# A change to a kernel

A Trainium2 kernel in raw Bass. Each change is traced through the code before it is run; then its result is given, and at the end why.

## The inputs

The reference program's inputs, by name, type and shape:

~~~text
L0_attn_x: float32 [4, 2048, 256]
L0_attn_sin: float32 [1369, 16]
L0_attn_cos: float32 [1369, 16]
L0_attn_w_qkv: float32 [256, 768]
L0_attn_b_qkv: float32 [768]
L0_attn_w_proj: float32 [256, 256]
L0_attn_b_proj: float32 [256]
L0_ffn_w_gate: float32 [704, 256]
L0_ffn_w_up: float32 [704, 256]
L0_ffn_w_down: float32 [256, 704]
~~~

## The kernel

This version passes the check below. Parts that the changes do not touch are left out, as marked.

~~~python
from contextlib import ExitStack
import concourse.bass as bass
from concourse import mybir
F32 = mybir.dt.float32
BF16 = mybir.dt.bfloat16
F32R = mybir.dt.float32r
I32 = mybir.dt.int32
ALU = mybir.AluOpType
ACT = mybir.ActivationFunctionType
AX = mybir.AxisListType
P = 128
B, N, C = 4, 2048, 256
H, DH = 16, 16
HALF = DH // 2
G = B * H
ROPE = 1369
PRE = N - ROPE
FF = 704
FH = FF // 2
BLK = 16
CT = C // P
CHUNK = 512
CHUNKS = N // CHUNK
NCH = B * CHUNKS
KT = N // P
TILES = B * KT
SCALE = 0.25
EPS = 1e-5
PARTS = 2
STACK = 3 * DH
MROWS = 3
ROWS = MROWS + STACK
SROW = 64
UNROLL = 4
FK = [(0, 128), (128, 128), (256, FH - 256)]
FULL, LESS = (0, 1, 3, 4), (2, 5)
BELOW = 1.0 + 2.0 ** -22
ROUND = 1.5 * 2.0 ** 22
EXPONENT = 0x7F800000
POWER_BITS, TO_LARGE = 0x40800000, 0x0B200000
STEADY = 1.25 * 2.0 ** 22
TILES_S = KT * CHUNKS
PAIRS = TILES_S // 2
S_BANKS, T_BANKS, O_BANK = 4, 3, 7
W_STEPS = (0, 3, 5)
AHEAD = 20
M_AFTER = 51
HALF_AFTER = (1, 3)
O_AFTER = 3
X_JOBS = B * N // CHUNK
JOBS = X_JOBS + B * CT * CHUNKS
JOB_BUFS = 3
JOB_AT = list(range(X_JOBS)) + [H * (b + 1) + 4 + j for b in range(B - 1) for j in range(CT * CHUNKS)]
FIRST_LATE = len(JOB_AT)
LATE_FROM = 6
LATE_STORE = 10
LONG = 5
VAR_STEPS = 6
LN_STEPS = 5
class Turn:
    def __init__(self, eng, i):
        self.eng, self.i, self.products = eng, i, {}
    def __mul__(self, k):
        if k not in self.products:
            self.products[k] = self.eng.snap(self.i * k)
        return self.products[k]
class At:
    def __init__(self, i, c):
        self.i, self.c, self.u = i, c, c % UNROLL
    def times(self, k, plus=0):
        return self.i * (UNROLL * k) + (self.c * k + plus)
    def back(self, steps):
        return At(self.i, self.c - steps)
    def static(self, c):
        return isinstance(self.i, int) and self.c == c
    def quad(self, k, plus=0):
        return self.i * k + (self.c // UNROLL * k + plus)
def wait_after(eng, sem, value):
    if not isinstance(value, int) or value > 0:
        eng.wait_ge(sem, value)
def run_straight(total, stages):
    for s in range(total + max(lag for lag, _ in stages)):
        for lag, fn in stages:
            if 0 <= s - lag < total:
                fn(At(0, s - lag))
def t_place(g, i):
    return 1 + g * (TILES_S + 1) + i + (i > M_AFTER)
def m_place(g):
    return 0 if g == 0 else 1 + (g - 1) * (TILES_S + 1) + M_AFTER + 1
def t_bank(place):
    return S_BANKS + place % T_BANKS
def bank_of_t(g, i):
    return i % O_BANK if g == G - 1 else t_bank(t_place(g, i))
def alone(g, i):
    return g * TILES_S + i + AHEAD >= (G - 1) * TILES_S
def norm_group(n, alone):
    if n.u != 3:
        return None
    if alone:
        return (n.back(-8), slice(4, 8)) if isinstance(n.i, int) and n.c >= TILES - 8 else None
    return n, slice(0, 8 if n.c >= 8 else 4)
def each_head(fn):
    for g in range(G):
        fn(At(0, g))
def layer_kernel(nc, x, xT, sinT, cosT, w_qk, w_v, b_qk, b_v, w_proj, b_proj, w_gate, w_up, w_down, eye, out):
    nc.disable_value_cache = True
    ctx = ExitStack()
    with ctx:
        def sb(name, shape, dt=F32):
            return ctx.enter_context(nc.sbuf_tensor(name, shape, dt))
        def sem(name):
            return ctx.enter_context(nc.semaphore(name))
        qk_dram = nc.dram_tensor("qk_parts", (B, 4, PARTS, 2, 8, HALF, N), F32, kind="Internal").ap()
        qk_heads = qk_dram.rearrange("b (m k) j s h d t -> (b m) k j s h d t", k=2)
        att_dram = nc.dram_tensor("att", (G, DH + 1, N), F32, kind="Internal").ap()
        xb_dram = nc.dram_tensor("x_and_bias", (B * N, C), F32, kind="Internal").ap()
        scaled_dram = nc.dram_tensor("att_scaled", (B, CT, P, N), F32, kind="Internal").ap()
        inv_dram = nc.dram_tensor("inverse_sums", (G, N), F32, kind="Internal").ap()
        ps = ctx.enter_context(nc.psum_tensor("ps", [P, 8, 512], F32))
        ident = sb("ident", [P, P])
        ident16 = sb("ident16", [P, P], BF16)
        v_all = sb("v_all", [P, B * H * KT * DH])
        wgT = sb("wgT", [P, CT, FF])
        wuT = sb("wuT", [P, CT, FF])
        wdT = sb("wdT", [P, 6, C])
        wp = sb("wp", [P, CT, C])
        bp_bc = sb("bp_bc", [P, C])
        ones = sb("ones", [P, KT])
        bv_t = sb("bv_t", [P, CT])[:, :]
        bv_cols = sb("bv_cols", [P, CT, P])
        arena_words = 22240
        arena = sb("arena", [P, arena_words])
        qst = [sb(f"qst{i}", [SROW + ROWS, N], F32R) for i in range(2)]
        kst = [sb(f"kst{i}", [SROW + ROWS, N], F32R) for i in range(2)]
        v_view = v_all[:, :].rearrange("p (b h t d) -> p b h t d", b=B, h=H, t=KT)
        def carve(start=0):
            at = [start]
            def take(words, pattern=None, dt=F32, **dims):
                a = arena[:, at[0]:at[0] + words]
                at[0] += words
                assert at[0] <= arena_words
                if dt != F32:
                    a = a.bitcast(dt)
                return a.rearrange(pattern, **dims) if pattern else a
            return take
        take = carve()
        qx = [take(4 * CHUNK, "p (m t) -> p m t", m=4) for _ in range(3)]
        rot = [take(4 * CHUNK, "p (m t) -> p m t", m=4) for _ in range(2)]
        hi = [take(4 * CHUNK, "p (m t) -> p m t", m=4) for _ in range(2)]
        cos_t = take(N)
        sin_t = take(N)
        m_rows_start = 12 * CHUNK + 8 * CHUNK + 8 * CHUNK + 2 * N
        xt = [take(CT * CHUNK, "p (c t) -> p c t", c=CT) for _ in range(2)]
        wqk = take(CT * 2 * C, "p (c n) -> p c n", c=CT)
        wv = take(CT * C, "p (c n) -> p c n", c=CT)
        bqk = take(4)
        phase_a_end = arena_words - 2 * (2 * KT + 4 * KT)
        WIDTHS = (6 * C, 6 * C, 2 * FF)
# ... lines 159 to 166 left out
        take = carve(phase_a_end)
        mx = [take(KT * 2, "p (q c) -> p q c", c=2) for _ in range(2)]
        nm = [take(KT) for _ in range(2)]
        res = [take(KT) for _ in range(2)]
        mp = [take(MROWS * KT // 2, "p (j q) -> p j q", dt=BF16, q=KT) for _ in range(2)]
        take = carve(m_rows_start)
        m_rows = [take(P)[0:MROWS * KT] for _ in range(2)]
        take = carve()
        pt = [take(N) for _ in range(2)]
        vs = [take(KT * 32, "p (t d) -> p t d", t=KT) for _ in range(2)]
        ost = [take(CHUNK) for _ in range(2)]
        sum_t = [take(KT) for _ in range(4)]
        at_r = [take(CT * P, "p (c t) -> p c t", c=CT) for _ in range(4)]
        jobs = [take(2 * CHUNK) for _ in range(JOB_BUFS)]
        xr_r = [take(C) for _ in range(4)]
        y_r = [take(C) for _ in range(LONG)]
        x1_r = [take(C) for _ in range(LONG)]
        xh_r = [take(C) for _ in range(4)]
        xm_r, xs_r = ([take(C) for _ in range(2)] for _ in range(2))
        xhT_r = [take(C, "p (c t) -> p c t", c=CT) for _ in range(2)]
        y2_r = [take(C) for _ in range(LONG)]
# ... lines 188 to 191 left out
        XB, HB = slice(0, C // BLK), slice(C // BLK, C // BLK + FF // BLK)
# ... lines 193 to 200 left out
        s_in = [sem(f"s_in{i}") for i in range(2)]
        t_in = [sem(f"t_in{i}") for i in range(2)]
        m_in = [sem(f"m_in{i}") for i in range(2)]
        ones_in = sem("ones_in")
        sum_in = [sem(f"sum_in{i}") for i in range(4)]
        job_in = [sem(f"job_in{i}") for i in range(JOB_BUFS)]
        job_out = [sem(f"job_out{i}") for i in range(JOB_BUFS)]
        job_done = sem("job_done")
        c_in = [sem(f"c_in{i}") for i in range(4)]
        parts_out = [sem(f"parts_out{i}") for i in range(2)]
        o_store = [sem(f"o_store{i}") for i in range(2)]
        inv_out = [sem(f"inv_out{i}") for i in range(4)]
        out_st = [sem(f"out_st{i}") for i in range(4)]
        w_pad, filled, w_step, w_quant, prep = (sem(n) for n in ("w_pad", "filled", "w_step", "w_quant", "prep"))
        wt_psum, wt_out, b_const, bias_psum, bias_done = (sem(n) for n in (
            "wt_psum", "wt_out", "b_const", "bias_psum", "bias_done"))
        qk_psum, qk_out, v_psum, v_out = (sem(n) for n in ("qk_psum", "qk_out", "v_psum", "v_out"))
        rot_ready, rotsin, t1_done, qr_done, hi_done, parts_ready = (sem(n) for n in (
            "rot_ready", "rotsin", "t1_done", "qr_done", "hi_done", "parts_ready"))
        s_psum, s_done, neg_max, m_step, m_split = (sem(n) for n in ("s_psum", "s_done", "neg_max", "m_step", "m_split"))
        mt_psum, mt_out, t_psum, p_ready = (sem(n) for n in ("mt_psum", "mt_out", "t_psum", "p_ready"))
        pv_step, v_staged, o_out, inverted = (sem(n) for n in ("pv_step", "v_staged", "o_out", "inverted"))
        proj_psum, y_done, y_step = (sem(n) for n in ("proj_psum", "y_done", "y_step"))
        var_step, root_done, ln_step, x1_done = (sem(n) for n in ("var_step", "root_done", "ln_step", "x1_done"))
        q_max, q_small, x_scaled, h_scaled, x_power, h_power, xq_step = (sem(n) for n in (
            "q_max", "q_small", "x_scaled", "h_scaled", "x_power", "h_power", "xq_step"))
        x_steady, h_steady = (sem(n) for n in ("x_steady", "h_steady"))
        xr_step, xh_done, xhT_psum, xhT_out = (sem(n) for n in ("xr_step", "xh_done", "xhT_psum", "xhT_out"))
        gu_psum, e_done, h_done = (sem(n) for n in ("gu_psum", "e_done", "h_done"))
        hq_step, hr_step, hq_done, hT_psum, hT_out, dn_psum = (sem(n) for n in (
            "hq_step", "hr_step", "hq_done", "hT_psum", "hT_out", "dn_psum"))
        y2_done, y2_step, o_done = (sem(n) for n in ("y2_done", "y2_step", "o_done"))
        wg_n, wu_n = (w.rearrange("p (r c) -> p r c", c=C) for w in w_nat[0:2])
        wd_n = w_nat[2].rearrange("p (r f) -> p r f", f=FF)
        LEFT = FF - 5 * P
        block = ctx.enter_context(nc.Block())
        @block.sync
        def _(sp):
            def load_rows(dst, src, loaded):
                sp.dma_start(dst[:, 0:5, :], src[0:5 * P, :].rearrange("(r p) c -> p r c", p=P)).then_inc(loaded, 16)
                sp.dma_start(dst[0:LEFT, 5, :], src[5 * P:FF, :]).then_inc(loaded, 16)
            def load_x(n):
                wait_after(sp, v_psum, n.times(2, -2))
                sp.dma_start(xt[n.u % 2], xT.rearrange("(c p) t -> p c t", p=P)[:, :, bass.ds(n.times(CHUNK), CHUNK)]
                             ).then_inc(xt_in[n.u % 2], 16)
            sp.dma_start(wqk, w_qk.rearrange("(c p) n -> p c n", p=P)).then_inc(wa_in, 16)
# ... lines 247 to 250 left out
            for tab, src in ((cos_t, cosT), (sin_t, sinT)):
                for s in range(2):
                    sp.dma_start(tab[64 * s:64 * s + 64, PRE:N],
                                 src[HALF * s:HALF * s + HALF, :].unsqueeze(0).broadcast_to([8, HALF, ROPE])
                                 ).then_inc(tab_in, 16)
            load_x(At(0, 1))
# ... lines 257 to 261 left out
            sp.dma_start(bv_t, b_v).then_inc(wp_in, 16)
            def load_rows_of(row, slot, bm, h8, loaded):
                heads = qk_heads[bm]
                q_rows, k_rows = (t[:, :].bitcast(F32) for t in (qst[slot], kst[slot]))
                sp.dma_start(k_rows[row:row + DH, :], heads[1, 0, :, h8]).then_inc(loaded, 16)
                sp.dma_start(k_rows[row + DH:row + 3 * DH, :], heads[1, 0:2, :, h8]).then_inc(loaded, 16)
                sp.dma_start(q_rows[row:row + 2 * DH, :], heads[0, 0:2, :, h8]).then_inc(loaded, 16)
                sp.dma_start(q_rows[row + 2 * DH:row + 3 * DH, :], heads[0, 0, :, h8]).then_inc(loaded, 16)
            def load_s(bm, h8):
                load_rows_of(SROW, h8 % 2, bm, h8, s_in[h8 % 2])
            def load_t(bm, h8):
                load_rows_of(MROWS, h8 % 2, bm, h8, t_in[h8 % 2])
            def store_parts(n):
                sp.wait_ge(parts_ready, n.times(1, 1))
                dst = qk_dram[n.quad(1)].rearrange("m j s h d t -> j (s h d) m t")
                for j, part in enumerate((hi[n.c % 2], qx[n.c % 3])):
                    sp.dma_start(dst[j, :, :, n.u * CHUNK:(n.u + 1) * CHUNK], part).then_inc(parts_out[n.c % 2], 16)
            def load_later_x(n):
                if not n.static(0) and not n.static(1):
                    load_x(n)
            def load_first_stack(n):
                if n.static(NCH - 3):
                    for p in range(2):
                        sp.wait_ge(parts_out[p], 16 * PARTS * CHUNKS // 2)
                    load_s(0, 0)
                    load_t(0, 0)
                    load_s(0, 1)
            run_straight(NCH, [(0, load_later_x), (3, store_parts), (3, load_first_stack)])
            for p in range(2):
                sp.wait_ge(parts_out[p], 16 * PARTS * NCH // 2)
            def load_maxima(g):
                sp.wait_ge(mt_out, g + 1)
                for j in range(MROWS):
                    sp.dma_start(qst[g % 2][j:j + 1, :].bitcast(F32),
                                 m_rows[g % 2][j * KT:(j + 1) * KT, :]).then_inc(m_in[g % 2], 16)
                    if g >= G - 2:
                        sp.dma_start(qst[g % 2][SROW + STACK + j:SROW + STACK + j + 1, :].bitcast(F32),
                                     m_rows[g % 2][j * KT:(j + 1) * KT, :]).then_inc(m_in[g % 2], 16)
            sp.wait_ge(b_const, 1)
# ... lines 301 to 306 left out
            def job_place(j):
                b, rest = divmod(j - X_JOBS, CT * CHUNKS)
                return b, rest // CHUNKS, slice(rest % CHUNKS * CHUNK, rest % CHUNKS * CHUNK + CHUNK)
            def load_job(j):
                buf, loaded = jobs[j % JOB_BUFS], job_in[j % JOB_BUFS]
# ... lines 312 to 319 left out
                b, ct, tokens = job_place(j)
                if j == X_JOBS + b * CT * CHUNKS:
                    for p in range(4):
                        sp.wait_ge(inv_out[p], 16 * (b + 1) * H // 4)
                heads = slice(ct * 8, ct * 8 + 8)
                sp.dma_start(buf[:, 0:CHUNK], att_v[b, heads, 0:DH, tokens]).then_inc(loaded, 16)
                sp.dma_start(buf[:, CHUNK:2 * CHUNK], inv_v[b, heads, tokens].unsqueeze(1).broadcast_to([8, DH, CHUNK])
                             ).then_inc(loaded, 16)
            def store_job(j):
                buf, stored = jobs[j % JOB_BUFS], job_out[j % JOB_BUFS]
                sp.wait_ge(job_done, j + 1)
                if j < X_JOBS:
                    sp.dma_start(xb_dram[j * CHUNK:(j + 1) * CHUNK, :].rearrange("(s p) c -> p s c", p=P),
                                 buf.rearrange("p (s c) -> p s c", c=C)).then_inc(stored, 16)
                else:
                    b, ct, tokens = job_place(j)
                    sp.dma_start(scaled_dram[b, ct, :, tokens], buf[:, 0:CHUNK]).then_inc(stored, 16)
            def head(bm, c):
                g = bm * 8 + c if isinstance(bm, int) else G // 2
                g1, g2, g3, bm_t, bm_s = (k if isinstance(bm, int) else sp.snap(k) for k in (
                    bm * 8 + (c - 1), bm * 8 + (c - 2), bm * 8 + (c - 3), bm + (c + 1) // 8, bm + (c + 2) // 8))
                if g < G - 1:
                    if g >= 1:
                        sp.wait_ge(t_psum, bm * (8 * TILES_S) + c * TILES_S)
                    load_t(bm_t, (c + 1) % 8)
                if g < G - 2:
                    sp.wait_ge(s_psum, bm * (8 * PAIRS) + (c + 1) * PAIRS)
                    load_s(bm_s, (c + 2) % 8)
                if 1 <= g <= G:
                    sp.wait_ge(o_out, bm * 8 + c)
                    for qb in range(CHUNKS):
                        sp.dma_start(att_dram[g1, :, qb * CHUNK:(qb + 1) * CHUNK],
                                     ost[(c - 1) % 2][32 * qb:32 * qb + DH + 1, :]).then_inc(o_store[(c - 1) % 2], 16)
                if 2 <= g <= G + 1:
                    if g >= 6:
                        sp.wait_ge(inv_out[(c - 2) % 4], bm * 32 + 16 * ((c - 6) // 4 + 1))
                    sp.wait_ge(o_store[c % 2], bm * (64 * CHUNKS) + 16 * CHUNKS * ((c - 2) // 2 + 2))
                    sp.dma_start(sum_t[(c - 2) % 4], att_dram[g2, DH, :].rearrange("(p t) -> p t", p=P)
                                 ).then_inc(sum_in[(c - 2) % 4], 16)
                if g >= 3:
                    sp.wait_ge(inverted, bm * 8 + (c - 2))
                    sp.dma_start(inv_dram[g3].rearrange("(p t) -> p t", p=P), sum_t[(c - 3) % 4]
                                 ).then_inc(inv_out[(c - 3) % 4], 16)
                if g - 2 in JOB_AT:
# ... lines 364 to 375 left out
            def load_tile(n):
                b, c = n // KT, n % 4
                if n >= 4:
                    sp.wait_ge(y_done, n - 3)
                tokens = slice(n % KT * P, n % KT * P + P)
                sp.dma_start(at_r[c], scaled_dram[b].rearrange("c p t -> p c t")[:, :, tokens]).then_inc(c_in[c], 16)
                sp.dma_start(xr_r[c], xb_dram[n * P:(n + 1) * P, :]).then_inc(c_in[c], 16)
            def jobs_stored(count):
                for p in range(JOB_BUFS):
                    sp.wait_ge(job_out[p], 16 * ((count - p + JOB_BUFS - 1) // JOB_BUFS))
# ... lines 386 to 390 left out
            for p in range(2):
                sp.wait_ge(o_store[p], 16 * CHUNKS * (G // 2 + 1))
            for j in range(FIRST_LATE, FIRST_LATE + 2):
                load_job(j)
# ... lines 395 to 404 left out
        def _(pe):
# ... lines 406 to 437 left out
            def project(n):
                p = n.u % 2
                pe.wait_ge(xt_in[p], n.quad(32, 16 * (n.u // 2 + 1)))
                for m in range(4):
                    wait_after(pe, qk_out, n.times(4, m - 3))
# ... lines 443 to 454 left out
            run_straight(NCH, [(0, project), (2, weights)])
            pe.wait_ge(qk_out, 4 * NCH)
            pe.wait_ge(prep, 6)
            def s_tile(g, i):
                pair = i // 2
                if i == 0:
                    pe.wait_ge(s_in[g.u % 2], g.quad(128, 64 * (g.u // 2 + 1)))
                if i % 2 == 0 and not (g.static(0) and pair < 2):
                    pe.wait_ge(s_done, g.times(PAIRS, pair - 1))
# ... lines 464 to 480 left out
            def m_tile(g):
                pe.wait_ge(m_split, g + 1)
                t_bank_free(m_place(g))
                nc.tensor.transpose(ps[0:MROWS * KT, t_bank(m_place(g)), 0:P // 2].bitcast(BF16),
                                    mp[g % 2].rearrange("p j q -> p (j q)"), ident16[:, :]).then_inc(mt_psum, 1)
            def t_tile(g, kb, qb):
                i = kb * CHUNKS + qb
                if i == 0:
                    pe.wait_ge(t_in[g.u % 2], g.quad(128, 64 * (g.u // 2 + 1)))
                    pe.wait_ge(m_in[g.c % 2], 16 * MROWS * (g.c // 2 + 1) + (16 * MROWS if g.c >= G - 2 else 0))
                if g.c < G - 1:
# ... lines 492 to 503 left out
            def pv(g, kb, half):
# ... lines 505 to 507 left out
                if half == 0:
                    pe.wait_ge(p_ready, g.times(TILES_S, CHUNKS * (kb + 1)))
                first = half * CHUNK // 2
                for qb in range(CHUNKS):
# ... lines 512 to 542 left out
            pe.wait_ge(b_const, 2)
            pe.wait_ge(v_out, 2 * NCH)
            pe.wait_ge(bias_done, 1)
            each_head(head)
# ... lines 547 to 550 left out
            def proj(n):
                pe.wait_ge(c_in[n.u], n.quad(32, 32))
                wait_after(pe, y_done, n.times(1))
                for ct in range(CT):
                    mm = nc.tensor.matmul(ps[:, 0, 0:C], at_r[n.u][:, ct], wp[:, ct], start=(ct == 0), stop=(ct == CT - 1))
                mm.then_inc(proj_psum, 1)
            def xT_tile(n):
                pe.wait_ge(xh_done, n.times(1, 1))
                wait_after(pe, xhT_out, n.times(1))
                wait_after(pe, hT_out, n.times(2, -4))
                for ct in range(CT):
                    mm = nc.tensor.transpose(ps[:, 1, C + ct * P:C + (ct + 1) * P],
                                             xh_r[n.u][:, ct * P:(ct + 1) * P], ident[:, :])
                mm.then_inc(xhT_psum, 1)
# ... lines 565 to 583 left out
            def down(n):
                wait_after(pe, y2_done, n.times(1))
                for j, k in enumerate(LESS + FULL):
                    if j in (0, len(LESS)):
                        pe.wait_ge(hT_out, n.times(2, 1 + (j > 0)))
                    nf = FK[k % 3][1]
                    mm = nc.tensor.matmul(ps[:, 7, 0:C], hT_r[n.u % 2][0:nf, j], wdT[0:nf, k],
                                          start=(j == 0), stop=(j == 5))
                mm.then_inc(dn_psum, 1)
            run_straight(TILES, [(7, xT_tile), (1, proj), (7, gate_up), (9, hT_tile), (9, down)])
        @block.scalar
        def _(act):
# ... lines 596 to 614 left out
            def v_out_of_psum(n):
                for v in range(2):
                    k0 = n.u * 4 + 2 * v
                    dst = v_all[:, bass.ds(n.quad(H * KT * DH), H * KT * DH)].rearrange("p (h t d) -> p t h d", h=H, t=KT)
                    nc.scalar.activation(dst[:, k0:k0 + 2], ps[:, 4 + v, :].rearrange("p (t h d) -> p t h d", t=2, h=H),
                                         ACT.Copy).then_inc(v_out, 1)
            def qk_out_of_psum(n):
                p = n.u % 2
                if n.c >= 3:
                    act.wait_ge(parts_out[(n.c - 3) % 2], 16 * PARTS * ((n.c - 3) // 2 + 1))
                for m in range(4):
                    act.wait_ge(qk_psum, n.times(4, m + 1))
                    nc.scalar.activation(qx[n.c % 3][:, m], ps[:, m, :], ACT.Identity, bias=bqk[:, m:m + 1],
                                         scale=1.0 if m % 2 else SCALE).then_inc(qk_out, 1)
                    if m == 0 and not n.static(0):
                        v_out_of_psum(n.back(1))
                act.wait_ge(qk_out, n.times(4, 4))
                wait_after(act, qr_done, n.times(1, -1))
                for a, b in ((0, 64), (64, 0)):
                    nc.scalar.activation(rot[p][a:a + 64], qx[n.c % 3][b:b + 64], ACT.Copy).then_inc(rot_ready, 1)
            run_straight(NCH, [(0, qk_out_of_psum), (2, weights_out)])
            act.wait_ge(v_psum, 2 * NCH)
            v_out_of_psum(At(0, NCH - 1))
            act.sem_inc(o_store[0], 16 * CHUNKS)
            act.sem_inc(o_store[1], 16 * CHUNKS)
            def maxima(g):
                act.wait_ge(mt_psum, g + 1)
                if g >= 2:
                    act.wait_ge(m_in[g % 2], 16 * MROWS * (g // 2))
                nc.scalar.activation(m_rows[g % 2], ps[0:MROWS * KT, t_bank(m_place(g)), 0:P // 2].bitcast(BF16), ACT.Copy
                                     ).then_inc(mt_out, 1)
            def out_of_psum(g):
                act.wait_ge(pv_step, g.times(KT, KT))
                act.wait_ge(o_store[g.u % 2], g.quad(32 * CHUNKS, 16 * CHUNKS * (g.u // 2 + 1)))
                nc.scalar.activation(ost[g.u % 2], ps[:, O_BANK, :], ACT.Copy).then_inc(o_out, 1)
            def head(g):
# ... lines 651 to 665 left out
            def norm1(n):
                act.wait_ge(ln_step, n.quad(LN_STEPS, LN_STEPS))
                wait_after(act, y2_done, n.times(1, 1 - LONG))
                nc.scalar.activation(x1_r[n.c % LONG], y_r[n.c % LONG], ACT.Identity, bias=shift[:, n.u:n.u + 1],
                                     scale=rstd[:, n.u:n.u + 1]).then_inc(x1_done, 1)
            def norm2(n):
                act.wait_ge(ln_step, n.quad(LN_STEPS, 3 * LN_STEPS))
                wait_after(act, out_st[n.u], n.quad(16))
                nc.scalar.activation(o_r[n.u], y2_r[n.c % LONG], ACT.Identity, bias=shift[:, 4 + n.u:5 + n.u],
                                     scale=rstd[:, 4 + n.u:5 + n.u]).then_inc(o_done, 1)
            def store_out(n):
                act.wait_ge(o_done, n.times(1, 1))
                act.dma_start(out[bass.ds(n.times(P), P), :], o_r[n.u]).then_inc(out_st[n.u], 16)
            def steady_x(n):
                act.wait_ge(x_power, n.times(1, 1))
                nc.scalar.activation(xs_r[n.u % 2], xm_r[n.u % 2], ACT.Identity, bias=steady[:, 0:1]).then_inc(x_steady, 1)
            def steady_h(n):
                act.wait_ge(h_power, n.times(1, 1))
                nc.scalar.activation(hs_r[n.u % 2], hm_r[n.u % 2], ACT.Identity, bias=steady[:, 0:1]).then_inc(h_steady, 1)
            def xT_out(n):
                act.wait_ge(xhT_psum, n.times(1, 1))
                wait_after(act, gu_psum, n.times(2, -2))
                nc.scalar.activation(xhT_r[n.u % 2], ps[:, 1, C:2 * C].rearrange("p (c t) -> p c t", c=CT),
                                     ACT.Copy).then_inc(xhT_out, 1)
# ... lines 690 to 698 left out
            def silu(n):
                wait_after(act, h_done, n.times(2, -2))
                for hf in range(2):
                    act.wait_ge(gu_psum, n.times(2, hf + 1))
                    nc.scalar.activation(e_r[n.u % 2][:, hf * FH:(hf + 1) * FH], ps[:, 2 + 2 * hf, 0:FH], ACT.Silu
                                         ).then_inc(e_done, 1)
# ... lines 705 to 710 left out
        def _(dve):
            def quantise(jobs):
                def v(a):
                    return a.rearrange("p (b e) -> p b e", e=BLK)
                def bc(a, blocks):
                    return a.unsqueeze(2).broadcast_to([P, blocks, BLK])
# ... lines 717 to 737 left out
            def quantise_weights(w):
                if w == 0:
                    dve.wait_ge(w_pad, 1)
                wait_after(dve, w_quant, 2 * w)
                dve.wait_ge(wffn_in[w], 32 if w < 2 else 16)
                quantise([(w_nat[w], w_nat[w], w_m[:, 0:WIDTHS[w]], w_am[w], w_sc[w], w_inv[w], w_step,
                           lambda k: 8 * w + k, WIDTHS[w] // BLK)])
# ... lines 745 to 752 left out
            nc.vector.tensor_copy(ident16[:, :], ident[:, :]).then_inc(prep, 1)
            dve.wait_ge(wp_in, 48)
            nc.vector.tensor_copy(bv_cols[:, :, :], bv_t.unsqueeze(2).broadcast_to([P, CT, P])).then_inc(prep, 1)
            dve.wait_ge(prep, 6)
            def times_cos(n):
                x = qx[n.c % 3]
                dve.wait_ge(rot_ready, n.times(2, 2))
                nc.vector.tensor_tensor(x, x, cos_t[:, n.u * CHUNK:(n.u + 1) * CHUNK].unsqueeze(1)
                                        .broadcast_to([P, 4, CHUNK]), ALU.mult).then_inc(t1_done, 1)
            def rope_and_high(n):
                p, x = n.u % 2, qx[n.c % 3]
                dve.wait_ge(rotsin, n.times(1, 1))
                dve.wait_ge(t1_done, n.times(1, 1))
                nc.vector.tensor_tensor(x, x, rot[p], ALU.add).then_inc(qr_done, 1)
                dve.wait_ge(qr_done, n.times(1, 1))
                if n.c >= 2:
                    dve.wait_ge(parts_out[p], 16 * PARTS * (n.c // 2))
                nc.vector.tensor_copy(hi[p].bitcast(F32R), x).then_inc(hi_done, 1)
            def later_weights(n):
                for w in (1, 2):
                    if n.static(W_STEPS[w]):
                        quantise_weights(w)
            run_straight(NCH, [(1, rope_and_high), (0, times_cos), (0, later_weights)])
            dve.wait_ge(bias_psum, 1)
            nc.vector.tensor_tensor(bp_bc[:, :], ps[:, 6, 0:C], bp_bc[:, :], ALU.add).then_inc(bias_done, 1)
            def maxima(g):
                for i in range(PAIRS):
                    bank = 2 * i % S_BANKS
                    dve.wait_ge(s_psum, g.times(PAIRS, i + 1))
                    nc.vector.tensor_reduce(mx[g.u % 2][:, i // 2, i % 2:i % 2 + 1],
                                            ps[:, bank:bank + 2, :].rearrange("p b t -> p (b t)"), AX.X, ALU.max
                                            ).then_inc(s_done, 1)
                    if i == PAIRS - 1:
                        dve.wait_ge(s_done, g.times(PAIRS, i + 1))
                        nc.vector.tensor_reduce(nm[g.u % 2], mx[g.u % 2], AX.X, ALU.max, negate=True).then_inc(neg_max, 1)
                    if i == 23 and g.c >= 4:
                        invert_sums(g.back(4))
            def invert_sums(g):
                dve.wait_ge(sum_in[g.u], g.quad(16, 16))
                nc.vector.reciprocal(sum_t[g.u], sum_t[g.u]).then_inc(inverted, 1)
            each_head(maxima)
            for g in range(G - 4, G):
# ... lines 795 to 797 left out
            def variance(n, alone):
# ... lines 799 to 806 left out
                if cols.stop == 8:
                    dve.wait_ge(y2_step, e.back(8).times(1, 1))
                nc.vector.tensor_tensor(g_d, g_bn[:, :, 1], g_bn[:, :, 4], ALU.subtract).then_inc(var_step, 1)
                nc.vector.tensor_tensor(g_var, g_bn[:, :, 2], g_bn[:, :, 5], ALU.add).then_inc(var_step, 1)
                nc.vector.tensor_tensor(g_sums, g_bn[:, :, 1], g_bn[:, :, 4], ALU.add).then_inc(var_step, 1)
# ... lines 812 to 818 left out
            def inverse_std(n, alone):
# ... lines 820 to 824 left out
                def link(k, ins):
                    ins.then_inc(ln_step, 1)
                    dve.wait_ge(ln_step, e.quad(LN_STEPS, k))
                dve.wait_ge(root_done, e.quad(1, 1))
                if cols.start == 0:
                    wait_after(dve, x1_done, e.times(1, -3))
# ... lines 831 to 838 left out
            def residual1(n):
                dve.wait_ge(proj_psum, n.times(1, 1))
                wait_after(dve, x1_done, n.times(1, 1 - LONG))
                nc.vector.tensor_tensor(y_r[n.c % LONG], ps[:, 0, 0:C], xr_r[n.u], ALU.add).then_inc(y_done, 1)
                dve.wait_ge(y_done, n.times(1, 1))
                nc.vector.bn_stats(bn[:, n.u], y_r[n.c % LONG]).then_inc(y_step, 1)
            def residual2(n):
                dve.wait_ge(dn_psum, n.times(1, 1))
                wait_after(dve, o_done, n.times(1, 1 - LONG))
                nc.vector.tensor_tensor(y2_r[n.c % LONG], ps[:, 7, 0:C], x1_r[n.c % LONG], ALU.add).then_inc(y2_done, 1)
                dve.wait_ge(y2_done, n.times(1, 1))
                nc.vector.bn_stats(bn[:, 4 + n.u], y2_r[n.c % LONG]).then_inc(y2_step, 1)
            def blocks(a):
                return a.rearrange("p (b e) -> p b e", e=BLK)
            def over(small, cols):
                return small[:, cols].unsqueeze(2).broadcast_to([P, cols.stop - cols.start, BLK])
            def scales(p, cols, turn):
                nc.vector.tensor_scalar(q_inv[p][:, cols], q_am[p][:, cols], BELOW / 6.0, 1e-12 * BELOW, ALU.mult, ALU.max
                                        ).then_inc(q_small, 1)
                nc.vector.tensor_scalar(q_sc[p][:, cols], q_am[p][:, cols], 1.0 / 6.0, 1e-12, ALU.mult, ALU.max
                                        ).then_inc(q_small, 1)
                dve.wait_ge(q_small, turn.times(3, 1))
                nc.vector.reciprocal(q_inv[p][:, cols], q_inv[p][:, cols]).then_inc(q_small, 1)
                dve.wait_ge(q_small, turn.times(3, 3))
            def largest_x(n):
                dve.wait_ge(x1_done, n.times(1, 1))
                wait_after(dve, xhT_psum, n.times(1, -3))
                wait_after(dve, xh_done, n.times(1, -1))
                nc.vector.tensor_reduce(q_am[n.u % 2][:, XB], blocks(x1_r[n.c % LONG]), AX.X, ALU.max, apply_absolute_value=True
                                        ).then_inc(q_max, 1)
            def largest_h(n):
                wait_after(dve, hq_done, n.times(2, -2))
                dve.wait_ge(h_done, n.times(2, 2))
                nc.vector.tensor_reduce(q_am[n.u % 2][:, HB], blocks(hh_r[n.u]), AX.X, ALU.max, apply_absolute_value=True
                                        ).then_inc(q_max, 1)
            def scale_x(n):
                nc.vector.tensor_tensor(blocks(xh_r[n.u]), blocks(x1_r[n.c % LONG]), over(q_inv[n.u % 2], XB), ALU.mult
                                        ).then_inc(x_scaled, 1)
            def scale_h(n):
                nc.vector.tensor_tensor(blocks(hh_r[n.u]), blocks(hh_r[n.u]), over(q_inv[n.u % 2], HB), ALU.mult
                                        ).then_inc(h_scaled, 1)
            def powers_x(n):
                dve.wait_ge(x_scaled, n.times(1, 1))
                nc.vector.tensor_scalar(xm_r[n.u % 2].bitcast(I32), xh_r[n.u].bitcast(I32), POWER_BITS, TO_LARGE,
                                        ALU.bitwise_and, ALU.bitwise_xor).then_inc(x_power, 1)
            def powers_h(n):
                dve.wait_ge(h_scaled, n.times(1, 1))
                nc.vector.tensor_scalar(hm_r[n.u % 2].bitcast(I32), hh_r[n.u].bitcast(I32), POWER_BITS, TO_LARGE,
                                        ALU.bitwise_and, ALU.bitwise_xor).then_inc(h_power, 1)
            def round_x(n):
                dve.wait_ge(x_power, n.times(1, 1))
                nc.vector.scalar_tensor_tensor(out=xh_r[n.u], in0=xm_r[n.u % 2], scalar=STEADY, in1=xh_r[n.u],
                                               op0=ALU.add, op1=ALU.add).then_inc(xq_step, 1)
            def round_h(n):
                dve.wait_ge(h_power, n.times(1, 1))
                nc.vector.scalar_tensor_tensor(out=hh_r[n.u], in0=hm_r[n.u % 2], scalar=STEADY, in1=hh_r[n.u],
                                               op0=ALU.add, op1=ALU.add).then_inc(hq_step, 1)
# ... lines 896 to 914 left out
            def quantise_last_h(n):
                if n.static(TILES - 2) or n.static(TILES - 1):
                    largest_h(n)
                    dve.wait_ge(q_max, n.c + TILES + 1)
                    scales(n.u % 2, HB, n.back(-2))
                    scale_h(n)
                    powers_h(n)
                    round_h(n)
            def silu_up(n):
                wait_after(dve, hT_psum, n.times(2, -6))
                for hf in range(2):
                    cols = slice(hf * FH, (hf + 1) * FH)
                    dve.wait_ge(e_done, n.times(2, hf + 1))
                    nc.vector.tensor_tensor(hh_r[n.u][:, cols], ps[:, 3 + 2 * hf, 0:FH], e_r[n.u % 2][:, cols],
                                            ALU.mult).then_inc(h_done, 1)
            run_straight(TILES, [
                (2, residual1), (3, lambda n: inverse_std(n, False)), (11, lambda n: inverse_std(n, True)), (6, quantise_xh), (8, quantise_last_h), (10, residual2),
                (2, lambda n: variance(n, False)), (10, lambda n: variance(n, True)), (7, silu_up)])
        @block.gpsimd
        def _(pool):
            nc.gpsimd.memset(wg_n[LEFT:P, 5, :], 0.0)
            nc.gpsimd.memset(wu_n[LEFT:P, 5, :], 0.0).then_inc(w_pad, 1)
            def round_weights(w):
                pool.wait_ge(w_step, 8 * w + 8)
                v, sc = w_nat[w].rearrange("p (b e) -> p b e", e=BLK), w_sc[w].unsqueeze(2)
                nc.gpsimd.tensor_tensor(w_nat[w], w_nat[w], w_m[:, 0:WIDTHS[w]], ALU.subtract).then_inc(w_quant, 1)
                pool.wait_ge(w_quant, 2 * w + 1)
                nc.gpsimd.tensor_tensor(v, v, sc.broadcast_to([P, WIDTHS[w] // BLK, BLK]), ALU.mult).then_inc(w_quant, 1)
            round_weights(0)
            pool.wait_ge(prep, 4)
            def times_sin(n):
                p = n.u % 2
                pool.wait_ge(rot_ready, n.times(2, 2))
                nc.gpsimd.tensor_tensor(rot[p], rot[p], sin_t[:, n.u * CHUNK:(n.u + 1) * CHUNK].unsqueeze(1)
                                        .broadcast_to([P, 4, CHUNK]), ALU.mult).then_inc(rotsin, 1)
            def low_part(n):
                x = qx[n.c % 3]
                pool.wait_ge(hi_done, n.times(1, 1))
                nc.gpsimd.tensor_tensor(x, x, hi[n.u % 2], ALU.subtract).then_inc(parts_ready, 1)
            def later_weights(n):
                for w in (1, 2):
                    if n.static(W_STEPS[w]):
                        round_weights(w)
            run_straight(NCH, [(0, times_sin), (1, low_part), (0, later_weights)])
            pool.wait_ge(parts_ready, NCH)
            for p in range(2):
                pool.wait_ge(parts_out[p], 16 * PARTS * NCH // 2)
            for s in range(2):
                mm = nc.gpsimd.memset(kst[s][0:MROWS, :].bitcast(F32), 1.0)
            mm.then_inc(b_const, 1)
            pool.wait_ge(b_const, 1)
            nc.gpsimd.memset(ones[:, :], 1.0)
            for p in range(2):
                nc.gpsimd.memset(vs[p][:, :, DH + 1:], 0.0)
                mm = nc.gpsimd.memset(vs[p][:, :, DH:DH + 1], 1.0)
            mm.then_inc(b_const, 1)
            pool.wait_ge(v_out, 2 * NCH)
            pool.wait_ge(b_const, 2)
            def stage_v(g):
                nc.gpsimd.tensor_copy(vs[g.u % 2][:, :, 0:DH], v_all[:, bass.ds(g.times(KT * DH), KT * DH)]
                                      .rearrange("p (t d) -> p t d", t=KT)).then_inc(v_staged, 1)
            def job(j):
                buf = jobs[j % JOB_BUFS]
                pool.wait_ge(job_in[j % JOB_BUFS], 32 * (j // JOB_BUFS + 1))
                if j < X_JOBS:
                    v = buf.rearrange("p (s c) -> p s c", c=C)
                    nc.gpsimd.tensor_tensor(v, v, bp_bc[:, :].unsqueeze(1).broadcast_to([P, 4, C]), ALU.add
                                            ).then_inc(job_done, 1)
                else:
                    nc.gpsimd.tensor_tensor(buf[:, 0:CHUNK], buf[:, 0:CHUNK], buf[:, CHUNK:2 * CHUNK], ALU.mult
                                            ).then_inc(job_done, 1)
            def split_maxima(g):
                p, first = g.u % 2, 3 * g.c
                pool.wait_ge(neg_max, g.c + 1)
                nc.gpsimd.tensor_tensor(mp[p][:, 0], nm[p], ones[:, :], ALU.mult).then_inc(m_step, 1)
                pool.wait_ge(m_step, first + 1)
                nc.gpsimd.tensor_tensor(res[p], nm[p], mp[p][:, 0], ALU.subtract).then_inc(m_step, 1)
                pool.wait_ge(m_step, first + 2)
                nc.gpsimd.tensor_tensor(mp[p][:, 1], res[p], ones[:, :], ALU.mult).then_inc(m_step, 1)
                pool.wait_ge(m_step, first + 3)
                nc.gpsimd.tensor_tensor(mp[p][:, 2], res[p], mp[p][:, 1], ALU.subtract).then_inc(m_split, 1)
                stage_v(g)
                if g.c - 2 in JOB_AT:
                    job(JOB_AT.index(g.c - 2))
            pool.wait_ge(bias_done, 1)
            each_head(split_maxima)
            pool.wait_ge(pv_step, G * KT)
            def late_job(n):
                j = (n.c - LATE_FROM) // 2 + FIRST_LATE
                if n.c % 2 == 0 and FIRST_LATE <= j < JOBS:
                    job(j)
            def rounded(t, steady, sc, step, at, done, blocks):
                v = t.rearrange("p (b e) -> p b e", e=BLK)
                nc.gpsimd.tensor_tensor(t, t, steady, ALU.subtract).then_inc(step, 1)
                pool.wait_ge(step, at)
                nc.gpsimd.tensor_tensor(v, v, sc.unsqueeze(2).broadcast_to([P, blocks, BLK]), ALU.mult).then_inc(done, 1)
            def round_x(n):
                pool.wait_ge(xq_step, n.times(1, 1))
                pool.wait_ge(x_steady, n.times(1, 1))
                rounded(xh_r[n.u], xs_r[n.u % 2], q_sc[n.u % 2][:, XB], xr_step, n.times(1, 1), xh_done, C // BLK)
            def round_h(n):
                p, nb = n.u % 2, FH // BLK
                pool.wait_ge(hq_step, n.times(1, 1))
                pool.wait_ge(h_steady, n.times(1, 1))
                for hf in range(2):
                    cols = slice(hf * FH, (hf + 1) * FH)
                    rounded(hh_r[n.u][:, cols], hs_r[p][:, cols], q_sc[p][:, HB.start + hf * nb:HB.start + (hf + 1) * nb], hr_step,
                            n.times(2, hf + 1), hq_done, nb)
            nc.gpsimd.memset(power[:, :], -0.5)
            nc.gpsimd.memset(steady[:, :], STEADY).then_inc(b_const, 1)
            pool.wait_ge(b_const, 3)
            def inverse_root(n, alone):
                if group := norm_group(n, alone):
                    e, cols = group
                    pool.wait_ge(var_step, e.quad(VAR_STEPS, VAR_STEPS))
                    wait_after(pool, ln_step, e.quad(LN_STEPS))
                    nc.gpsimd.tensor_tensor(std[:, cols], var[:, cols], power[:, cols], ALU.pow).then_inc(root_done, 1)
            run_straight(TILES, [(6, round_x), (2, lambda n: inverse_root(n, False)), (10, lambda n: inverse_root(n, True)),
                                 (8, round_h), (8, late_job)])
def kernel(**inputs):
# ... lines 1035 to 1039 left out
    def halves_first(t):
        rows = t.shape[0]
        return t.reshape(rows, 2, 2, 8, 2, HALF).transpose(0, 2, 1, 4, 3, 5).reshape(rows, 2 * C)
# ... lines 1043 to 1060 left out
    args = [nc.dram_tensor(f"in_{k}", v.shape, mybir.dt.from_np(v.dtype), kind="ExternalInput").ap()
            for k, v in arrays.items()]
    out = nc.dram_tensor("out", (B * N, C), F32, kind="ExternalOutput").ap()
# ... lines 1064 to 1067 left out
~~~

## The check

Each version is built for the chip and then run in the instruction-level simulator with its race detector on. The run must end, and the outputs must be finite and agree with the reference within bounds. A version can fail by a data race, a semaphore race, a deadlock, NaN or inf, wrong values, a read of memory that it has not written, or a refusal by the build. The simulator fills memory that was never written with NaN and refuses most reads of bytes that still belong to an earlier tile.

## Change 1, to the kernel above

~~~diff
--- before.py
+++ after.py
@@ -55,6 +55,9 @@
 LATE_FROM = 6
 LATE_STORE = 10
 LONG = 5
+PIECES = 2
+FIRST_SPLIT = 5
+SPLIT_AT = (2, 5)
 VAR_STEPS = 6
 LN_STEPS = 5
 class Turn:
@@ -112,6 +115,8 @@
             return ctx.enter_context(nc.semaphore(name))
         qk_dram = nc.dram_tensor("qk_parts", (B, 4, PARTS, 2, 8, HALF, N), F32, kind="Internal").ap()
         qk_heads = qk_dram.rearrange("b (m k) j s h d t -> (b m) k j s h d t", k=2)
+        raw_dram = nc.dram_tensor("qk_whole", (B, 4, 2, 8, HALF, N), F32, kind="Internal").ap()
+        raw_heads = raw_dram.rearrange("b (m k) s h d t -> (b m) k (s h d) t", k=2)
         att_dram = nc.dram_tensor("att", (G, DH + 1, N), F32, kind="Internal").ap()
         xb_dram = nc.dram_tensor("x_and_bias", (B * N, C), F32, kind="Internal").ap()
         scaled_dram = nc.dram_tensor("att_scaled", (B, CT, P, N), F32, kind="Internal").ap()
@@ -146,7 +151,7 @@
         take = carve()
         qx = [take(4 * CHUNK, "p (m t) -> p m t", m=4) for _ in range(3)]
         rot = [take(4 * CHUNK, "p (m t) -> p m t", m=4) for _ in range(2)]
-        hi = [take(4 * CHUNK, "p (m t) -> p m t", m=4) for _ in range(2)]
+        whole, high = (take(N) for _ in range(2))
         cos_t = take(N)
         sin_t = take(N)
         m_rows_start = 12 * CHUNK + 8 * CHUNK + 8 * CHUNK + 2 * N
@@ -175,7 +180,7 @@
         pt = [take(N) for _ in range(2)]
         vs = [take(KT * 32, "p (t d) -> p t d", t=KT) for _ in range(2)]
         ost = [take(CHUNK) for _ in range(2)]
-        sum_t = [take(KT) for _ in range(4)]
+        sum_t = [sb(f"sum_t{i}", [P, KT])[:, :] for i in range(4)]
         at_r = [take(CT * P, "p (c t) -> p c t", c=CT) for _ in range(4)]
         jobs = [take(2 * CHUNK) for _ in range(JOB_BUFS)]
         xr_r = [take(C) for _ in range(4)]
@@ -208,6 +213,7 @@
         job_done = sem("job_done")
         c_in = [sem(f"c_in{i}") for i in range(4)]
         parts_out = [sem(f"parts_out{i}") for i in range(2)]
+        whole_in, split_out = (sem(n) for n in ("whole_in", "split_out"))
         o_store = [sem(f"o_store{i}") for i in range(2)]
         inv_out = [sem(f"inv_out{i}") for i in range(4)]
         out_st = [sem(f"out_st{i}") for i in range(4)]
@@ -215,8 +221,8 @@
         wt_psum, wt_out, b_const, bias_psum, bias_done = (sem(n) for n in (
             "wt_psum", "wt_out", "b_const", "bias_psum", "bias_done"))
         qk_psum, qk_out, v_psum, v_out = (sem(n) for n in ("qk_psum", "qk_out", "v_psum", "v_out"))
-        rot_ready, rotsin, t1_done, qr_done, hi_done, parts_ready = (sem(n) for n in (
-            "rot_ready", "rotsin", "t1_done", "qr_done", "hi_done", "parts_ready"))
+        rot_ready, rotsin, t1_done, qr_done, high_done, split_done = (sem(n) for n in (
+            "rot_ready", "rotsin", "t1_done", "qr_done", "high_done", "split_done"))
         s_psum, s_done, neg_max, m_step, m_split = (sem(n) for n in ("s_psum", "s_done", "neg_max", "m_step", "m_split"))
         mt_psum, mt_out, t_psum, p_ready = (sem(n) for n in ("mt_psum", "mt_out", "t_psum", "p_ready"))
         pv_step, v_staged, o_out, inverted = (sem(n) for n in ("pv_step", "v_staged", "o_out", "inverted"))
@@ -272,23 +278,36 @@
             def load_t(bm, h8):
                 load_rows_of(MROWS, h8 % 2, bm, h8, t_in[h8 % 2])
             def store_parts(n):
-                sp.wait_ge(parts_ready, n.times(1, 1))
-                dst = qk_dram[n.quad(1)].rearrange("m j s h d t -> j (s h d) m t")
-                for j, part in enumerate((hi[n.c % 2], qx[n.c % 3])):
-                    sp.dma_start(dst[j, :, :, n.u * CHUNK:(n.u + 1) * CHUNK], part).then_inc(parts_out[n.c % 2], 16)
+                sp.wait_ge(qr_done, n.times(1, 1))
+                dst = raw_dram[n.quad(1)].rearrange("m s h d t -> (s h d) m t")
+                sp.dma_start(dst[:, :, n.u * CHUNK:(n.u + 1) * CHUNK], qx[n.c % 3]).then_inc(parts_out[n.c % 2], 16)
+            def load_whole(bm, k):
+                wait_after(sp, split_out, 16 * PARTS * (2 * bm + k))
+                sp.dma_start(whole, raw_heads[bm, k]).then_inc(whole_in, 16)
+            def store_split(bm, k):
+                sp.wait_ge(split_done, PIECES * (2 * bm + k + 1))
+                for j, part in enumerate((high, whole)):
+                    sp.dma_start(qk_heads[bm, k, j].rearrange("s h d t -> (s h d) t"), part).then_inc(split_out, 16)
             def load_later_x(n):
                 if not n.static(0) and not n.static(1):
                     load_x(n)
-            def load_first_stack(n):
-                if n.static(NCH - 3):
+            def split_first(n):
+                if n.c == FIRST_SPLIT:
                     for p in range(2):
-                        sp.wait_ge(parts_out[p], 16 * PARTS * CHUNKS // 2)
+                        sp.wait_ge(parts_out[p], 16 * CHUNKS // 2)
+                    load_whole(0, 0)
+                if n.c == FIRST_SPLIT + 3:
+                    store_split(0, 0)
+                    load_whole(0, 1)
+                if n.c == FIRST_SPLIT + 6:
+                    store_split(0, 1)
+                    sp.wait_ge(split_out, 16 * PARTS * 2)
                     load_s(0, 0)
                     load_t(0, 0)
                     load_s(0, 1)
-            run_straight(NCH, [(0, load_later_x), (3, store_parts), (3, load_first_stack)])
+            run_straight(NCH, [(0, load_later_x), (3, store_parts), (3, split_first)])
             for p in range(2):
-                sp.wait_ge(parts_out[p], 16 * PARTS * NCH // 2)
+                sp.wait_ge(parts_out[p], 16 * NCH // 2)
             def load_maxima(g):
                 sp.wait_ge(mt_out, g + 1)
                 for j in range(MROWS):
@@ -338,6 +357,17 @@
                 g = bm * 8 + c if isinstance(bm, int) else G // 2
                 g1, g2, g3, bm_t, bm_s = (k if isinstance(bm, int) else sp.snap(k) for k in (
                     bm * 8 + (c - 1), bm * 8 + (c - 2), bm * 8 + (c - 3), bm + (c + 1) // 8, bm + (c + 2) // 8))
+                if bm < G // 8 - 1:
+                    if c == 0:
+                        load_whole(bm + 1, 0)
+                    if c == 2:
+                        store_split(bm + 1, 0)
+                    if c == 3:
+                        load_whole(bm + 1, 1)
+                    if c == 5:
+                        store_split(bm + 1, 1)
+                    if c == 6:
+                        sp.wait_ge(split_out, 16 * PARTS * 2 * (bm + 2))
                 if g < G - 1:
                     if g >= 1:
                         sp.wait_ge(t_psum, bm * (8 * TILES_S) + c * TILES_S)
@@ -621,7 +651,7 @@
             def qk_out_of_psum(n):
                 p = n.u % 2
                 if n.c >= 3:
-                    act.wait_ge(parts_out[(n.c - 3) % 2], 16 * PARTS * ((n.c - 3) // 2 + 1))
+                    act.wait_ge(parts_out[(n.c - 3) % 2], 16 * ((n.c - 3) // 2 + 1))
                 for m in range(4):
                     act.wait_ge(qk_psum, n.times(4, m + 1))
                     nc.scalar.activation(qx[n.c % 3][:, m], ps[:, m, :], ACT.Identity, bias=bqk[:, m:m + 1],
@@ -759,20 +789,16 @@
                 dve.wait_ge(rot_ready, n.times(2, 2))
                 nc.vector.tensor_tensor(x, x, cos_t[:, n.u * CHUNK:(n.u + 1) * CHUNK].unsqueeze(1)
                                         .broadcast_to([P, 4, CHUNK]), ALU.mult).then_inc(t1_done, 1)
-            def rope_and_high(n):
+            def rope(n):
                 p, x = n.u % 2, qx[n.c % 3]
                 dve.wait_ge(rotsin, n.times(1, 1))
                 dve.wait_ge(t1_done, n.times(1, 1))
                 nc.vector.tensor_tensor(x, x, rot[p], ALU.add).then_inc(qr_done, 1)
-                dve.wait_ge(qr_done, n.times(1, 1))
-                if n.c >= 2:
-                    dve.wait_ge(parts_out[p], 16 * PARTS * (n.c // 2))
-                nc.vector.tensor_copy(hi[p].bitcast(F32R), x).then_inc(hi_done, 1)
             def later_weights(n):
                 for w in (1, 2):
                     if n.static(W_STEPS[w]):
                         quantise_weights(w)
-            run_straight(NCH, [(1, rope_and_high), (0, times_cos), (0, later_weights)])
+            run_straight(NCH, [(1, rope), (0, times_cos), (0, later_weights)])
             dve.wait_ge(bias_psum, 1)
             nc.vector.tensor_tensor(bp_bc[:, :], ps[:, 6, 0:C], bp_bc[:, :], ALU.add).then_inc(bias_done, 1)
             def maxima(g):
@@ -947,18 +973,24 @@
                 pool.wait_ge(rot_ready, n.times(2, 2))
                 nc.gpsimd.tensor_tensor(rot[p], rot[p], sin_t[:, n.u * CHUNK:(n.u + 1) * CHUNK].unsqueeze(1)
                                         .broadcast_to([P, 4, CHUNK]), ALU.mult).then_inc(rotsin, 1)
-            def low_part(n):
-                x = qx[n.c % 3]
-                pool.wait_ge(hi_done, n.times(1, 1))
-                nc.gpsimd.tensor_tensor(x, x, hi[n.u % 2], ALU.subtract).then_inc(parts_ready, 1)
+            def split(u, piece):
+                cols = slice(piece * N // PIECES, (piece + 1) * N // PIECES)
+                pool.wait_ge(whole_in, 16 * (u + 1))
+                nc.gpsimd.tensor_copy(high[:, cols].bitcast(F32R), whole[:, cols]).then_inc(high_done, 1)
+                pool.wait_ge(high_done, PIECES * u + piece + 1)
+                nc.gpsimd.tensor_tensor(whole[:, cols], whole[:, cols], high[:, cols], ALU.subtract).then_inc(split_done, 1)
+            def split_first(n):
+                for u in range(2):
+                    piece = n.c - FIRST_SPLIT - 3 * u - 2
+                    if 0 <= piece < PIECES:
+                        split(u, piece)
             def later_weights(n):
                 for w in (1, 2):
                     if n.static(W_STEPS[w]):
                         round_weights(w)
-            run_straight(NCH, [(0, times_sin), (1, low_part), (0, later_weights)])
-            pool.wait_ge(parts_ready, NCH)
+            run_straight(NCH, [(0, times_sin), (0, split_first), (0, later_weights)])
             for p in range(2):
-                pool.wait_ge(parts_out[p], 16 * PARTS * NCH // 2)
+                pool.wait_ge(parts_out[p], 16 * NCH // 2)
             for s in range(2):
                 mm = nc.gpsimd.memset(kst[s][0:MROWS, :].bitcast(F32), 1.0)
             mm.then_inc(b_const, 1)
@@ -994,6 +1026,9 @@
                 pool.wait_ge(m_step, first + 3)
                 nc.gpsimd.tensor_tensor(mp[p][:, 2], res[p], mp[p][:, 1], ALU.subtract).then_inc(m_split, 1)
                 stage_v(g)
+                if g.c % 8 in SPLIT_AT and g.c // 8 < G // 8 - 1:
+                    for piece in range(PIECES):
+                        split(2 * (g.c // 8 + 1) + SPLIT_AT.index(g.c % 8), piece)
                 if g.c - 2 in JOB_AT:
                     job(JOB_AT.index(g.c - 2))
             pool.wait_ge(bias_done, 1)
~~~

### Trace

1. The hunks, in order.
 - Constants `PIECES = 2`, `FIRST_SPLIT = 5`, `SPLIT_AT = (2, 5)`.
 - New DRAM `qk_whole`, viewed as `raw_heads[bm, k]` of shape [128, 2048].
 - `hi` (2 x 2048 words) becomes `whole` and `high` (2048 words each).
 - `sum_t` moves from the arena to four own [128, 16] tensors.
 - New semaphores `whole_in`, `split_out`, `high_done`, `split_done`; `hi_done` and `parts_ready` go.
 - SP: `store_parts` becomes one DMA per chunk after `qr_done`; `load_whole`, `store_split`, `split_first` are new; the first stack loads move from chunk 13 to chunk 11.
 - SP `head`: loads and stores of the next half-batch at c = 0, 2, 3, 5, and a wait at c = 6.
 - ACT: the `parts_out` wait loses its factor PARTS.
 - DVE: `rope` loses the high copy and its `parts_out` wait.
 - Pool: `low_part` goes, `split` comes, in the first phase and in `split_maxima`.

2. Arena words. `qx` is 0..6144, `rot` 6144..10240, `whole` 10240..12288, `high` 12288..14336, tables to 18432, as before. In the attention phase `pt` is 0..4096, `vs` to 5120, `ost` to 6144, `at_r` 6144..7168, `jobs` 7168..10240. Does a job buffer overlap `whole`? With `sum_t` out of the arena, `jobs` ends exactly at 10240, so no. `xr_r` and `y_r` do overlap, but belong to the tile phase; the last split is unit 15, at head 53 of 64.

3. Space. The printed `sb` tensors add up to 209608 bytes per partition before: v_all 65536, arena 88960, the four stacks 32768, the weights 19456, the rest 2888. The change adds 256, giving 209864 against about 212992. Further lines are left out; growth is small.

4. Shapes and operands. `raw_dram[n.quad(1)]` gives batch c//4, viewed as (s h d)=128, m=4, t; the source is `qx` [128, 4, 512]. `qk_heads[bm, k, j]` flattens to [128, 2048]. These match. Pool's new copy and subtract both use SBUF, which GpSimd may access. Whether its copy rounds to `F32R` exactly as the vector copy did is something the Trainium skill does not say.

5. First splits. SP loads unit 0 after store 5; Pool splits at chunks 7 and 8; SP stores at n.c = 8 and loads unit 1; Pool splits at 10 and 11; SP stores at 11. Could SP and Pool block each other? SP step 8 needs `qr_done` 6, hence `rotsin` of chunk 5, before Pool's chunk 7. SP step 11 needs `qr_done` 9, hence `times_sin(8)`, which Pool issues before its second piece at chunk 8. SP step 14 needs chunk 11, likewise first. No cycle.

6. Splits inside heads. At head 2 SP blocks in `store_split(1, 0)` until `split_done` is 6, which Pool reaches after `neg_max` 3. Scores of head 2 need `load_s` of head 2, issued at SP head 0. Existing `wait_ge(t_psum, ...)` at head 2 already requires all of T for head 1, so its maxima were loaded earlier. Pool runs `split` before `job`, and SP reaches `load_job` after `store_split`, so the orders agree. At c = 6, `16 * PARTS * 2 * (bm + 2)` is 128 for bm = 0: units 0 to 3, two stores of 16 each. That precedes `load_s` of the next bm. `load_whole` always waits for every earlier `split_out`, so `whole` and `high` are not overwritten under a store.

7. Removed waits. The vector engine lost `dve.wait_ge(parts_out[p], 16 * PARTS * (n.c // 2))`. Formerly that made store n start only once store n-2, on the same `parts_out` semaphore, had landed. ACT still waits with `act.wait_ge(parts_out[(n.c - 3) % 2], 16 * ((n.c - 3) // 2 + 1))`: at n = 3, value 16 from store 0. Can store 2 add to `parts_out[0]` before store 0 has landed? `qr_done` 3 follows ACT's chunk 2, which carries no `parts_out` wait, so that path does not order them.

8. Another path: SP issues store n at step n+3, after `load_x(n+3)`, whose wait is `v_psum` at 2n+4, that is V of chunk n+1. V sits in banks 4 and 5 only, so V of chunk n+1 must follow ACT's read of V(n); the PE wait itself is in left-out `project`. ACT reads V(n) in `v_out_of_psum(n.back(1))` at chunk n+1, after its wait for store n-2. So store 2 does follow store 0, and in the middle store 4 follows store 2; the suspicion of step 7 does not hold for those. The waits of 32 at n.c = 5 are sound by the same chain.

9. The last trips. `load_later_x` ends at chunk 15, SP step 15, alongside store 12. Stores 13, 14 and 15 run at steps 16 to 18 with no `load_x`. The last one waited for `v_psum` 28, V of chunk 13, which follows ACT's chunk 13 and its wait for store 10 only. Store 13 waits for `qr_done` 14, from `rope(13)`, which needs `rot_ready` 28 and `rotsin` 14; both come from chunk 13.

10. ACT's chunk 14 waits for `parts_out[1]` at 16 * (11 // 2 + 1) = 96, meant for stores 1, 3, 5, 7, 9, 11. Does anything put store 13 after store 11 has landed, or after that wait? SP's step 14 waits for `split_done` and for `split_out`, whose last two DMAs are issued after store 11, but the Trainium skill says on DMA that completion is not FIFO per issuing engine. So nothing does. Store 13's sixteen increments can fill in for store 11's, and ACT may then write `qx[2]` while store 11 still reads it. Chunk 15 repeats this: wait 112 on `parts_out[0]`, for store 12, against store 14. The skill also describes exactly this fault: two DMAs in flight on one semaphore let the wait pass early.

11. Remaining places. The final waits of 128 per parity are full totals and sound. `whole_in` has one load in flight at a time. `sum_t` keeps its guards `sum_in`, `inverted`, `inv_out`. Pool's `vs` memsets follow the full `parts_out` total. Stack rows are loaded after `split_out` 64; where the unprinted weight buffers lie is left out.

12. Weighing. The rest closes. The removed vector wait leaves two stores of one parity unordered at the tail, where ACT waits on a partial count: chunk 14 first. The likely report is a wait on `parts_out` that different increments can meet; the possible overwrite of `qx` is its consequence. On most timings values would be right, so a failure depends on the detector judging by order rather than timing. The forecast is a semaphore race.

Verdict before the run: it fails with a semaphore race (chance of passing: 33 in 100).

### Result

The version failed with a semaphore race.

~~~text
SemaphoreRace: SP (I-151) increments semaphore 131:parts_out0 from 112 to 128 and is not ordered after Activation (I-29408)'s wait for it >= 112, which can be met by SP (I-147) (incremented it to 112) and also by this update: on hardware the wait may pass after either.
~~~

## Trying a fix

Step 10 found this: I-147 is store 12, I-151 store 14, and `wait for it >= 112` is chunk 15's in `qk_out_of_psum`. Chunk 14 has the same fault against store 13. Each store must follow the landing of its parity's previous one; `store_parts` can order both.

~~~diff
--- before.py
+++ after.py
@@ -280,4 +280,6 @@
             def store_parts(n):
                 sp.wait_ge(qr_done, n.times(1, 1))
+                if n.c >= 2:
+                    sp.wait_ge(parts_out[n.c % 2], 16 * (n.c // 2))
                 dst = raw_dram[n.quad(1)].rearrange("m s h d t -> (s h d) m t")
                 sp.dma_start(dst[:, :, n.u * CHUNK:(n.u + 1) * CHUNK], qx[n.c % 3]).then_inc(parts_out[n.c % 2], 16)
~~~

Before store 14, SP now waits for 112 on `parts_out[0]`, the full total of stores 0 to 12; before store 13 it waits for 96 on the other. Each later increment then follows those that ACT counts, and the waits for 32 gain the same order. SP waits only for DMAs already issued, so no cycle arises. The main risk is a hidden second fault: values after Pool's `F32R` copy, or the schedule of splits inside heads. Chance of passing: 77 in 100.

The patched version passed the check.

The run confirms that ordering same-parity stores clears the report; it was not run on a chip. The patch cures the fault. It adds an order only at the tail, since by step 8 the earlier stores already followed the store two back; store 15 has no later partial count to protect. "Each store must follow the landing" is too strong: following ACT's wait also suffices. "Chunk 14 has the same fault" is unproven, likely false: SP's `split_out` wait, before store 13, likely orders it after store 11.

## Why change 1 failed

The deciding rule is in the message, and the Trainium skill on DMA gives its hardware basis: increments of two DMAs in flight on one semaphore can satisfy a wait early. In the passing kernel DVE's `dve.wait_ge(parts_out[p], 16 * PARTS * (n.c // 2))` held each store behind the one two back; the change deleted it. A chip could be harmed: ACT could overwrite `qx[0]` while store 12 reads it.

The trace in hindsight. The forecast was right. Steps 9 and 10 decided it; step 10's second pair, "wait 112 on `parts_out[0]`, for store 12, against store 14", is the pair reported.

Step 12's "chunk 14 first" is wrong: the message names the wait of chunk 15. Step 10's "So nothing does" is likely wrong for store 13: SP waits for `split_out` 64, whose last two stores were issued behind store 11. By the skill's engine rule (k = 16 for 128 partitions), each engine's strongly ordered increment lands after its earlier writes, so store 11 had landed. The run speaks for the checker counting this: it reported store 14, not store 13.

Step 8 rested on left-out `project`. The pass of the patched version settles, for the checker, the doubt about Pool's `F32R` copy and the head schedule.

To carry over. When a change deletes a wait that kept two DMAs on one semaphore apart, check, through the last trips where other loads stop, that the next DMA on that semaphore follows every wait for a partial count, or follows the landing of the DMA that the wait is meant for.
